# A change to a kernel

A Trainium2 kernel in raw Bass for eight cores. Each change is traced through the code before it is run; then its result is given, and at the end why.

## The inputs

From the reference program:

~~~python
kernel_name = 'mk_prb_d2_jaxref_r8_d1d3a8'
~~~

The reference program's inputs, by name, type and shape, before any split over the cores:

~~~text
L0_attn_x: float32 [4, 1024, 128]
L0_attn_WQ: float32 [128, 128]
L0_attn_WK: float32 [128, 128]
L0_attn_WO: float32 [128, 128]
L0_attn_Winv: float32 [128, 128]
L0_attn_U_b: float32 [128, 64]
L0_attn_V_b: float32 [128, 64]
L0_attn_W_b: float32 [128, 64]
L0_attn_bias_b: float32 [128]
L0_attn_U_t: float32 [128, 64]
L0_attn_V_t: float32 [128, 64]
L0_attn_W_t: float32 [128, 64]
L0_attn_X_t: float32 [128, 64]
L0_attn_bias_t: float32 [128]
L0_attn_alpha_bi: float32 []
L0_attn_alpha_tri: float32 []
L0_ffn_W1: float32 [8, 128, 512]
L0_ffn_b1: float32 [8, 512]
L0_ffn_W2: float32 [8, 256, 128]
L0_ffn_b2: float32 [8, 128]
L0_ffn_Wr: float32 [128, 8]
L0_ffn_br: float32 [8]
L1_attn_c_attn_w: float32 [128, 384]
L1_attn_c_attn_b: float32 [384]
L1_attn_c_proj_w: float32 [128, 128]
L1_attn_c_proj_b: float32 [128]
L1_ffn_w_freq_real: float32 [128, 128]
L1_ffn_w_freq_imag: float32 [128, 128]
L1_ffn_bias: float32 [128]
~~~

## The kernel

This version passes the check below. Parts that the changes do not touch are left out, as marked.

~~~python
from contextlib import ExitStack
import numpy as np
import concourse.bass as bass
from concourse import mybir
F32 = mybir.dt.float32
F32R = mybir.dt.float32r
ALU = mybir.AluOpType
ACT = mybir.ActivationFunctionType
AX = mybir.AxisListType
B, T, D, R = 4, 1024, 128, 64
E, HF = 8, 256
NH, HD = 16, 8
ST = 4
# ... lines 14 to 17 left out
HALVES = N_CORES // B
P = 128
OWN = T // HALVES
NO = OWN // P
NG = OWN // ST
NTL = NO + 1
# ... lines 24 to 31 stand in the diff
SCALE = float(np.float32(1) / np.sqrt(np.float32(HD)))
LN1 = (slice(0, 3), slice(3, NX))
KW = 2 * NG + P
HG = 4
# ... lines 36 to 38 left out
PARTS = ("local", "own", "other")
EARLY = dict(ident=P, Wr=E, br=E, desc=E, flag=1, nflag=1, otherm=1, low=2)
PACK0 = dict(Winv=D, WO=D, WQ=D, WK=D, vb=3 * R, wb=3 * R, ub=2 * R, ut=R, xt=R, bias_b=1, bias_t=1, al_bi=1,
             al_tri=1, al_rows=1, b1=2 * HF // P * E)
PACK1 = dict(wrep=2 * NH * 32, wv=D, wf=2 * D, dft=3 * D, cproj=D, bqk=2 * HG, bv=D)
def columns(pack):
    at, out = 0, {}
    for name, n in pack.items():
        out[name] = slice(at, at + n)
        at += n
    return out, at
class Chain:
    def __init__(self, eng, sem):
        self.eng, self.sem, self.n = eng, sem, 0
    def __call__(self, ins):
        self.n += 1
        ins.then_inc(self.sem, 1)
        self.eng.wait_ge(self.sem, self.n)
# ... lines 57 to 102 left out
DVE_PIECE = PIECE[0, 2]
# ... lines 104 to 117 left out
        self.before = dict.fromkeys("VKANMSPOTYUF", 0)
# ... lines 119 to 123 left out
        return sum(self.before[k] for k in MISC)
# ... lines 125 to 130 left out
def build(nc, a, out):
    with ExitStack() as ctx:
        def sb(name, shape, dt=F32):
            return ctx.enter_context(nc.sbuf_tensor(name, shape, dt))
        def sem(name):
            return ctx.enter_context(nc.semaphore(name))
        banks = ctx.enter_context(nc.psum_tensor("banks", [P, 8, 512], F32))
        bank = [banks[:, i, :] for i in range(8)]
        (early_at, early_n), (pack0_at, pack0_n), (pack1_at, pack1_n) = columns(EARLY), columns(PACK0), columns(PACK1)
        x = sb("x_tok", [P, NX, D])
        early, pack0, pack1 = sb("early", [P, early_n]), sb("pack0", [P, pack0_n]), sb("pack1", [P, pack1_n])
        experts = sb("experts", [P, E, 2 * HF + 2 * D])
        bias2, rcount = sb("bias2", [2, 2 * D]), sb("rcount", [P, TOK])
        e_ = {k: early[:, v] for k, v in early_at.items()}
        w = {k: pack0[:, v] for k, v in pack0_at.items()}
        w1 = {k: pack1[:, v] for k, v in pack1_at.items()}
        ident = e_["ident"]
        b1 = w["b1"].rearrange("p (k e) -> p k e", e=E)
        stats, ln = sb("stats", [P, NX, 6]), sb("ln", [P, 7, NX])
        moments = sb("moments", [P, NX, 2])
        power, warm = sb("power", [P, NX]), sb("warm", [P, 1])
        xst, gsum = sb("xst", [P, NX, D]), sb("gsum", [P, 3, D])
        ones = sb("ones", [P, 512])
        xnT, z, zs = sb("xnT", [P, TOK]), sb("z", [P, TOK]), sb("zs", [P, TOK])
        carry = sb("carry", [P, 2])
        xh, xl = sb("xh", [P, TOK], F32R), sb("xl", [P, TOK], F32R)
        W1s = sb("W1s", [P, 2 * E, 2 * HF], F32R)
        KE = GH * TOK // (2 * HF)
        W1h, W1l = ([W1s[:, (k * KE + e) if e < KE else 2 * KE + k * (E - KE) + e - KE, :] for e in range(E)]
                    for k in range(2))
        LQ, LK, UB, UTb = sb("LQ", [P, 3 * R]), sb("LK", [P, 4 * R]), sb("UB", [P, D]), sb("UTb", [R + E + 1, D])
        woT, bb = sb("woT", [P, D]), sb("bb", [P, 2])
        lg, gt, gs = sb("lg", [P, NTL, E]), sb("gt", [P, 3, NTL, E]), sb("gs", [P, 4, NTL])
        w9 = sb("w9", [P, NTL, E + 1])
        CW = max(hi - lo for lo, hi in CHUNKS) * P
        sa, sB, sc, tc = sb("sa", [P, CW]), sb("sB", [P, CW]), sb("sc", [R, CW]), sb("tc", [R, CW])
        triw = sb("triw", [R + E + 1, TOK])
        UT, b2a, tri, w9T = UTb[0:R, :], UTb[R:, :], triw[0:R, :], triw[R:, :]
        sil, actT = sb("sil", [P, 2, CW]), sb("actT", [P, 2, 2, CW])
        identr = sb("identr", [P, P], F32R)
        xn2, xn2T = sb("xn2", [P, NTL, D]), sb("xn2T", [P, TOK])
        xn2h, xn2l = sb("xn2h", [P, TOK], F32R), sb("xn2l", [P, TOK], F32R)
# ... lines 173 to 177 left out
        mstr, mloc = sb("mstr", [P, OWN]), sb("mloc", [P, P])
        mstr_r, mloc_r = sb("mstr_r", [P, OWN], F32R), sb("mloc_r", [P, P], F32R)
# ... lines 180 to 185 left out
        qs, ks, qm = sb("qs", [P, HG, OWN], F32R), sb("ks", [P, 2, TOK], F32R), sb("qm", [P, 2, PW], F32R)
        kz0 = sb("kz", [P, GH, TOK], F32R)
# ... lines 188 to 192 left out
        free = experts[:, :, :].rearrange("p e n -> p (e n)")
        pT = free[:, 0:8 * 512].rearrange("p (u q) -> p u q", u=8)
        onum = free[:, 8 * 512:9 * 512].rearrange("p (u q) -> p u q", u=2)
        on = free[:, 9 * 512:10 * 512].rearrange("p (t d) -> p t d", t=NO)
        oT = free[:, 10 * 512:11 * 512].rearrange("p (k q) -> p k q", k=PAIRS)
        xo_in, xh_ready, xn2h_ready = sem("xo_in"), sem("xh_ready"), sem("xn2h_ready")
        x_in, early_in, pack0_in, pack1_in = sem("x_in"), sem("early_in"), sem("pack0_in"), sem("pack1_in")
        small_in, rcount_in = sem("small_in"), sem("rcount_in")
        expert_in = [sem(f"expert_in{e}") for e in range(E)]
        g_chain, d_chain = sem("g_chain"), sem("d_chain")
        g_const, mask_ready, warm_ready = sem("g_const"), sem("mask_ready"), sem("warm_ready")
        var_ready, root_ready = sem("var_ready"), sem("root_ready")
        ln_ready, xn_ready, xno_ready, gsum_ready = sem("ln_ready"), sem("xn_ready"), sem("xno_ready"), sem("gsum_ready")
        xT_ps, gT_ps, xT_ready, xl_ready = sem("xT_ps"), sem("gT_ps"), sem("xT_ready"), sem("xl_ready")
        scan_ready, z_ready = sem("scan_ready"), sem("z_ready")
        set1_ps, set1_sb, set2_ps, set2_sb = sem("set1_ps"), sem("set1_sb"), sem("set2_ps"), sem("set2_sb")
        bb_ready, g_ps, g_sb = sem("bb_ready"), sem("g_ps"), sem("g_sb")
        lg_ps, dif_ready, tanh_ready, w9_ready = sem("lg_ps"), sem("dif_ready"), sem("tanh_ready"), sem("w9_ready")
        w9_ps, w9T_ready, lg_used = sem("w9_ps"), sem("w9T_ready"), sem("lg_used")
        r_ps, r_act, r_dve = sem("r_ps"), sem("r_act"), sem("r_dve")
        w1h_ready, w1l_ready, w1l1_ready = sem("w1h_ready"), sem("w1l_ready"), sem("w1l1_ready")
        h_ps, sil_ready, h_used = sem("h_ps"), sem("sil_ready"), sem("h_used")
        y_ps, y_used = sem("y_ps"), sem("y_used")
        xn2_ready, xn2_ps, xn2T_ready, xn2l_ready = sem("xn2_ready"), sem("xn2_ps"), sem("xn2T_ready"), sem("xn2l_ready")
        wreph_ready, wrepl_ready, identr_ready = sem("wreph_ready"), sem("wrepl_ready"), sem("identr_ready")
        m_ps, m_used = sem("m_ps"), {b: sem(f"m_used{b}") for b in FILLS_OF}
        hp_ready = sem("hp_ready")
        qk_ready, k_rows, kz_clear = sem("qk_ready"), [sem(f"k_rows{g}") for g in range(HG)], sem("kz_clear")
        k0_ready = sem("k0_ready")
        a_ps, a_used, n_hi, n_ready, qm_ready = sem("a_ps"), sem("a_used"), sem("n_hi"), sem("n_ready"), sem("qm_ready")
        v_ready, s_ps, p_ready, p_used = sem("v_ready"), sem("s_ps"), sem("p_ready"), sem("p_used")
        on_ready, rd_ready, on_done = sem("on_ready"), sem("rd_ready"), sem("on_done")
        oT_ready, f_ps, out_ready, out_done = sem("oT_ready"), sem("f_ps"), sem("out_ready"), sem("out_done")
        block = ctx.enter_context(nc.Block())
        cols = [slice(lo * P, hi * P) for lo, hi in CHUNKS]
        width = [(hi - lo) * P for lo, hi in CHUNKS]
        def sub(c, t):
            return slice((t - CHUNKS[c][0]) * P, (t - CHUNKS[c][0] + 1) * P)
# ... lines 231 to 237 left out
        def pair(p):
            return slice(p * PW, (p + 1) * PW)
        def misc_full(eng, wk):
            eng.wait_ge(m_ps, wk.fills() + 1)
# ... lines 242 to 252 stand in the diff
                        PIECE[g, m] for m, v in enumerate(PIECES[g]) if v[0] == "K")):
                    sp.wait_ge(*converted(wk.piece()))
                    if g >= KZ:
                        sp.wait_ge(s_ps, (g - KZ + 1) * PAIRS * SETS)
                    n = TOK if g else PIECES[0][1][2]
                    for r in range(GH):
                        rows = slice(32 * r, 32 * r + 32)
                        sp.dma_start(kz[g % KZ][rows, r, 0:n].bitcast(F32),
                                     ks[rows, g % 2, 0:n].bitcast(F32)).then_inc(k_rows[g], 16)
            wk = Walk()
            sp.wait_ge(kz_clear, 1)
            wk.run(layer1, EARLY_STEPS)
            sp.wait_ge(kz_clear, 2)
            wk.run(layer1, GAP_STEPS + STEPS)
            for i in range(2):
                sp.wait_ge(out_ready, i + 1)
                sp.dma_start(out[:, 2 * i:2 * i + 2, :], x[:, 2 * i:2 * i + 2, :]).then_inc(out_done, 16)
            sp.wait_ge(out_done, 2 * 16)
        @block.scalar
        def _(act):
            S = nc.scalar
# ... lines 274 to 280 stand in the diff
            def xn2T_out(c):
                act.wait_ge(xn2l_ready, c + 1)
                S.activation(xn2T[:, cols[c]], bank[X2B[c]][:, 0:width[c]], ACT.Copy).then_inc(xn2T_ready, 1)
            def high(e):
                act.wait_ge(expert_in[e], 16)
                S.activation(W1h[e], experts[:, e, 0:2 * HF], ACT.Copy).then_inc(w1h_ready, 1)
            def xT_out(c):
                act.wait_ge(xl_ready, c + 1)
                S.activation(xnT[:, cols[c]], bank[6 + c][:, 0:width[c]], ACT.Copy).then_inc(xT_ready, 1)
            def xh_out(c):
                act.wait_ge(xT_ps, c + 1)
                S.activation(xh[:, cols[c]], bank[6 + c][:, 0:width[c]], ACT.Copy).then_inc(xh_ready, 1)
            def layer1(wk, kind, g, i):
                if kind == "K":
# ... lines 295 to 308 left out
                    S.activation(hp[piece % SLOTS][:, 0:n], o, ACT.Identity, scale=(lowq[:, :], e_["low"][:, 1:2])[k],
                                 bias=bl[:, k, g:g + 1]).then_inc(hp_ready if piece == DVE_PIECE else m_used[wk.misc()], 1)
                elif kind == "V":
                    misc_full(act, wk)
                    at = 0
                    for lo, hi in V_SLOTS[i]:
                        n = (hi - lo) * D
                        last = S.activation(vaug[:, lo:hi, :, 0:HD], bank[wk.misc()][:, at:at + n]
                                            .rearrange("p (j h e) -> p j h e", h=NH, e=HD), ACT.Copy)
                        at += n
                    last.then_inc(m_used[wk.misc()], 1)
                elif kind == "S":
# ... lines 321 to 324 left out
                    S.activation(pT[:, n % 8, :], bank[score_bank(n)[0]], ACT.Exp,
                                 bias=e_["otherm"] if PARTS[i // 2] == "other" else 0.0).then_inc(p_ready, 1)
                elif kind == "O":
# ... lines 328 to 330 left out
                    S.activation(onum[:, g % 2, :], bank[OB][:, pair(g % PAIRS)], ACT.Copy).then_inc(on_ready, 1)
                elif kind == "T":
                    normalised[g] = (m_used[wk.misc()], wk.of_bank() + 1)
                elif kind == "U":
                    misc_full(act, wk)
                    S.activation(oT[:, g, :], bank[wk.misc()][:, 0:PW], ACT.Copy).then_inc(m_used[wk.misc()], 1)
            normalised, wk = {}, Walk()
            act.wait_ge(g_chain, 1)
            S.activation(warm[:, :], power[:, 0:1], ACT.Silu)
# ... lines 340 to 353 stand in the diff
                    S.activation(xst[:, t, :], x[:, t, :], ACT.Identity, scale=ln[:, 5, t:t + 1],
                                 bias=ln[:, 6, t:t + 1]).then_inc(xno_ready, 1)
                act.wait_ge(early_in, 16)
                S.activation(identr[:, :], ident, ACT.Copy).then_inc(identr_ready, 1)
            def folded():
                act.wait_ge(set2_ps, 1)
                S.activation(LQ[:, :], bank[6][:, 0:3 * R], ACT.Copy)
                S.activation(LK[:, 0:3 * R], bank[6][:, 3 * R:6 * R], ACT.Copy)
                S.activation(LK[:, 3 * R:4 * R], w["xt"], ACT.Copy)
                S.activation(UB[:, :], bank[6][:, 6 * R:6 * R + D], ACT.Identity, scale=w["al_rows"])
                S.activation(UT, bank[7][0:R, 0:D], ACT.Identity, scale=w["al_tri"][0:R, :])
                S.activation(b2a[0:1, :], bank[7][0:1, D:2 * D], ACT.Copy).then_inc(set2_sb, 1)
            def half_difference():
                act.wait_ge(dif_ready, 1)
                S.activation(gs[:, 3, :], gs[:, 2, :], ACT.Tanh, scale=0.5).then_inc(tanh_ready, 1)
            def routing_out():
                act.wait_ge(small_in, 2 * 16)
                act.wait_ge(w9_ps, 1)
                S.activation(w9T[:, 0:512], bank[6][R:R + E + 1, :], ACT.Copy)
                S.activation(w9T[:, 512:TOK], bank[6][R + 32:R + 32 + E + 1, 0:P], ACT.Copy).then_inc(w9T_ready, 1)
            for c in range(2):
                n = width[c]
                for e in range(E):
                    for j in range(2):
                        u = c * 2 * E + 2 * e + j
                        act.wait_ge(h_ps, u + 1)
                        if u >= 2:
# ... lines 381 to 392 stand in the diff
                    if e == R_AT[c]:
                        act.wait_ge(r_ps, c * 5 + 1)
                        if c:
                            act.wait_ge(r_dve, 1)
                        S.activation(sa[:, 0:n], bank[6][:, 0:n], ACT.Copy).then_inc(r_act, 1)
                    if e == R_AT[c] + 1:
                        act.wait_ge(r_ps, c * 5 + 3)
# ... lines 400 to 408 stand in the diff
                        S.activation(wreph[:, :, :, :], wrep, ACT.Copy).then_inc(wreph_ready, 1)
                        act.wait_ge(mask_ready, 1)
                        S.activation(mstr_r[:, :], mstr[:, :], ACT.Copy)
                        S.activation(mloc_r[:, :], mloc[:, :], ACT.Copy).then_inc(identr_ready, 1)
                        S.activation(lowq[:, :], e_["low"][:, 0:1], ACT.Copy, scale=SCALE)
                        S.activation(bl[:, 1, :], w1["bqk"][:, HG:2 * HG], ACT.Identity, scale=e_["low"][:, 1:2])
                        S.activation(bqs[:, :], w1["bqk"][:, 0:HG], ACT.Copy, scale=SCALE).then_inc(identr_ready, 1)
                        act.wait_ge(identr_ready, 3)
                        S.activation(bl[:, 0, :], bqs[:, :], ACT.Identity, scale=e_["low"][:, 0:1]).then_inc(identr_ready, 1)
                    if c == 0 and e == 6:
                        act.wait_ge(g_ps, 1)
                        S.activation(aT[:, :, :], bank[7][:, 0:2 * D].rearrange("p (k n) -> p k n", k=2), ACT.Copy,
                                     scale=1.0 / D).then_inc(g_sb, 1)
                    if c == 1 and e == 0:
                        act.wait_ge(g_ps, 2)
                        S.activation(G[:, :], bank[7][:, 2 * D:3 * D], ACT.Copy).then_inc(g_sb, 1)
# ... lines 425 to 430 left out
            S.activation(ln[:, 4, 0:1], ones[:, 0:1], ACT.Exp)
# ... lines 432 to 436 left out
        def _(pool):
            G_ = nc.gpsimd
            link = Chain(pool, g_chain)
            link(G_.memset(power[:, :], -0.5))
            G_.memset(qm[:, :, :].bitcast(F32), 0.0).then_inc(warm_ready, 1)
            G_.memset(ones[:, :], 1.0)
# ... lines 443 to 445 left out
                pool.wait_ge(var_ready, turn)
                G_.tensor_tensor(ln[:, 2, t], ln[:, 1, t], power[:, t], ALU.pow).then_inc(root_ready, 1)
            def low(e):
                pool.wait_ge(w1h_ready, e + 1)
# ... lines 450 to 469 stand in the diff
                link(G_.memset(mloc[:, :], 0.0))
                G_.affine_select(out=mstr[:, :], in_=mstr[:, :], compare_op=ALU.is_ge, fill=MASK,
                                 base=-(ST - 1), pattern=[[1, OWN]], channel_multiplier=-ST)
                link(G_.affine_select(out=mloc[:, :], in_=mloc[:, :], compare_op=ALU.is_ge, fill=MASK,
# ... lines 474 to 476 left out
                link(last)
# ... lines 478 to 482 left out
            def masks_clear():
                link(G_.memset(mask1[:, :, :], 0.0))
            def masks_global():
                G_.affine_select(out=mask1[:, :, 0:NG], in_=mask1[:, :, 0:NG], compare_op=ALU.is_ge, fill=MASK,
                                 base=-(ST - 1), pattern=[[P, NO], [-ST, NG]], channel_multiplier=1)
                pool.wait_ge(early_in, 16)
                G_.tensor_tensor(mask1[:, :, NG:2 * NG], ones[:, 0:NO * NG].rearrange("p (t k) -> p t k", t=NO),
                                 e_["otherm"].unsqueeze(2).broadcast_to([P, NO, NG]), ALU.mult)
# ... lines 491 to 527 left out
        def _(dve):
            link = Chain(dve, d_chain)
            V = nc.vector
            def variance(t):
                for k in range(t.start, t.stop):
                    last = V.bn_aggr(moments[:, k, :], stats[:, k, :])
                link(last)
                V.tensor_scalar(ln[:, 1, t], moments[:, t, 1], EPS, None, ALU.add).then_inc(var_ready, 1)
            def inverse_sd(t, turn):
# ... lines 537 to 539 left out
                link(V.tensor_tensor(s0, r, r, ALU.mult))
                link(V.scalar_tensor_tensor(out=s0, in0=s0, scalar=-0.5, in1=var, op0=ALU.mult, op1=ALU.mult))
                link(V.scalar_tensor_tensor(out=rstd, in0=s0, scalar=1.5, in1=r, op0=ALU.add, op1=ALU.mult))
                if turn == 2:
                    link(V.scalar_tensor_tensor(out=nmr, in0=mean, scalar=-1.0, in1=rstd, op0=ALU.mult, op1=ALU.mult))
            def normalise(dst, t):
                return V.tensor_scalar(dst[:, t, :], x[:, t, :], moments[:, t, 0:1], ln[:, 5, t:t + 1],
                                       ALU.subtract, ALU.mult)
            def statistics(lo, hi):
                for t in range(lo, hi):
                    last = V.bn_stats(stats[:, t, :], x[:, t, :])
                return last
            def normalise1(c):
                inverse_sd(LN1[c], c + 1)
                dve.sem_inc(ln_ready, 1)
                for t in range(*CHUNKS[c]):
                    last = normalise(xst, t)
                last.then_inc(xn_ready, 1)
            def x_low(c):
                dve.wait_ge(xh_ready, c + 1)
                V.tensor_tensor(xl[:, cols[c]], bank[6 + c][:, 0:width[c]], xh[:, cols[c]].bitcast(F32),
                                ALU.subtract).then_inc(xl_ready, 1)
# ... lines 562 to 576 stand in the diff
                link(V.tensor_tensor(lg[:, :, :], bank[5][:, 3 * D:3 * D + NTL * E].rearrange("p (t e) -> p t e", t=NTL),
                                     e_["br"].unsqueeze(1).broadcast_to(wide), ALU.add))
                dve.sem_inc(lg_used, 1)
                top(lg[:, :, :], gt[:, 0, :, :], gs[:, 0, :], gs[:, 3, :])
            def second_best():
                link(V.scalar_tensor_tensor(out=gt[:, 1, :, :], in0=gt[:, 0, :, :], scalar=-3.0e38, in1=lg[:, :, :],
                                            op0=ALU.mult, op1=ALU.add))
                top(gt[:, 1, :, :], gt[:, 2, :, :], gs[:, 1, :], gs[:, 3, :])
                V.tensor_tensor(gs[:, 2, :], gs[:, 1, :], gs[:, 0, :], ALU.subtract).then_inc(dif_ready, 1)
            wide = [P, NTL, E]
            def top(logits, hot, best, tmp):
                link(V.tensor_reduce(best, logits, AX.X, ALU.max))
                link(V.tensor_tensor(hot, logits, best.unsqueeze(2).broadcast_to(wide), ALU.is_equal))
                link(V.tensor_tensor(hot, hot, e_["desc"].unsqueeze(1).broadcast_to(wide), ALU.mult))
                link(V.tensor_reduce(tmp, hot, AX.X, ALU.max))
                link(V.tensor_tensor(hot, hot, tmp.unsqueeze(2).broadcast_to(wide), ALU.is_equal))
# ... lines 593 to 602 stand in the diff
                V.scalar_tensor_tensor(out=z[:, OWN:TOK], in0=zs[:, OWN:TOK], scalar=carry[:, 1:2],
                                       in1=rcount[:, OWN:TOK], op0=ALU.add, op1=ALU.mult).then_inc(z_ready, 1)
            def routing():
                dve.wait_ge(tanh_ready, 1)
                V.tensor_scalar(gs[:, 0, :], gs[:, 3, :], -0.5, 0.5, ALU.mult, ALU.add)
                link(V.tensor_scalar(gs[:, 1, :], gs[:, 3, :], 0.5, 0.5, ALU.mult, ALU.add))
                V.tensor_tensor(gt[:, 0, :, :], gt[:, 0, :, :], gs[:, 0, :].unsqueeze(2).broadcast_to(wide), ALU.mult)
                link(V.tensor_tensor(gt[:, 2, :, :], gt[:, 2, :, :], gs[:, 1, :].unsqueeze(2).broadcast_to(wide), ALU.mult))
                V.tensor_tensor(w9[:, :, 1:E + 1], gt[:, 0, :, :], gt[:, 2, :, :], ALU.add).then_inc(w9_ready, 1)
            def statistics2(c, lo, hi):
                dve.wait_ge(y_used, c * E + E)
                return statistics(lo, hi)
            def normalise2(c):
                for t in range(*CHUNKS[c]):
                    last = normalise(xn2, t)
                last.then_inc(xn2_ready, 1)
            def tokens_low(c):
                dve.wait_ge(xn2h_ready, c + 1)
                V.tensor_tensor(xn2l[:, cols[c]], bank[X2B[c]][:, 0:width[c]], xn2h[:, cols[c]].bitcast(F32),
                                ALU.subtract).then_inc(xn2l_ready, 1)
            def weigh(c, e):
                k = c * E + e
                dve.wait_ge(w9_ready, 1)
                dve.wait_ge(y_ps, k + 1)
                if k:
                    dve.wait_ge(y_used, k)
                for t in range(*CHUNKS[c]):
                    last = V.scalar_tensor_tensor(out=x[:, t, :], in0=bank[4 + e % 2][:, sub(c, t)],
                                                  scalar=w9[:, t, e + 1:e + 2], in1=x[:, t, :],
                                                  op0=ALU.mult, op1=ALU.add)
                last.then_inc(y_used, 1)
            for c, (lo, hi) in enumerate(CHUNKS):
                n = width[c]
                for e in range(E):
                    for j in range(2):
                        u = c * 2 * E + 2 * e + j
                        dve.wait_ge(sil_ready, u + 1)
                        if u == 4:
                            dve.wait_ge(y_ps, 1)
                        V.scalar_tensor_tensor(out=actT[:, e % 2, j, 0:n], in0=bank[2 * (u % 2) + 1][:, 0:n],
                                               scalar=b1[:, 2 + j, e:e + 1], in1=sil[:, u % 2, 0:n],
# ... lines 644 to 657 stand in the diff
                        V.tensor_tensor(sB[:, 0:n], sa[:, 0:n], bank[7][:, 0:n], ALU.mult).then_inc(r_dve, 1)
                    if e == R_AT[c] + 1:
                        dve.wait_ge(r_ps, c * 5 + 4)
                        dve.wait_ge(r_act, c * 2 + 2)
                        V.tensor_tensor(tc[:, 0:n], sc[:, 0:n], bank[7][0:R, 0:n], ALU.mult).then_inc(r_dve, 1)
                        dve.wait_ge(r_dve, c * 4 + 2)
                        V.tensor_tensor(tri[:, cols[c]], tc[:, 0:n], bank[7][R:2 * R, 0:n], ALU.mult).then_inc(r_dve, 1)
                    if e == R_AT[c] + 2:
                        dve.wait_ge(r_ps, c * 5 + 5)
                        dve.wait_ge(y_used, c * E + e - 1)
                        V.tensor_tensor(x[:, lo:hi, :], x[:, lo:hi, :],
                                        bank[7][:, 0:n].rearrange("p (t d) -> p t d", d=D), ALU.add).then_inc(r_dve, 1)
                        dve.wait_ge(r_dve, c * 4 + 4)
                    if c * E + e >= 2:
                        weigh(*((c, e - 1) if e else (0, E - 1)))
                    if c and e == 0:
                        statistics2(0, 0, 1)
                    if c and e == 1:
                        link(statistics2(0, 1, CHUNKS[0][1]))
                    if c and e == LN2_AT - 3:
                        variance(slice(*CHUNKS[0]))
# ... lines 679 to 685 left out
            def layer1(wk, kind, g, i):
                if kind == "K" and wk.piece() == DVE_PIECE:
# ... lines 688 to 690 left out
                    for r in range(GH):
                        rows = slice(32 * r, 32 * r + 32)
                        V.scalar_tensor_tensor(out=kz[0][rows, r, lo:hi], in0=bank[wk.misc()][rows, 0:n],
                                                      scalar=w1["bqk"][rows, HG + g:HG + g + 1],
                                                      in1=hp[DVE_PIECE % SLOTS][rows, 0:n].bitcast(F32),
                                                      op0=ALU.add, op1=ALU.subtract).then_inc(k0_ready, 1)
                    dve.wait_ge(k0_ready, GH)
                    dve.sem_inc(m_used[wk.misc()], 1)
                elif kind == "Y":
                    lo, hi = CHUNKS[0] if i == 0 else (CHUNKS[1][0], NO)
                    misc_full(dve, wk)
                    V.tensor_tensor(x[:, lo:hi, :], x[:, lo:hi, :],
                                    bank[wk.misc()][:, 0:(hi - lo) * D].rearrange("p (t d) -> p t d", d=D),
                                    ALU.add).then_inc(m_used[wk.misc()], 1)
# ... lines 705 to 719 left out
                elif kind == "N":
# ... lines 721 to 723 left out
                    V.tensor_scalar(hi, top4, -1.0, None, ALU.mult).then_inc(n_hi, 1)
                    dve.wait_ge(n_hi, g + 1)
                    V.scalar_tensor_tensor(out=lo, in0=top4, scalar=-1.0, in1=hi.bitcast(F32),
                                           op0=ALU.mult, op1=ALU.subtract).then_inc(n_ready, 1)
                elif kind == "M":
# ... lines 729 to 731 left out
                    V.tensor_tensor(qm[:, g % 2, :], bank[wk.misc()][:, 0:PW],
                                    qs[:, g // PAIRS, pair(g % PAIRS)].bitcast(F32), ALU.add).then_inc(qm_ready, 1)
                    dve.wait_ge(qm_ready, g + 1)
                    dve.sem_inc(m_used[wk.misc()], 1)
                elif kind == "T":
# ... lines 737 to 742 left out
                    V.tensor_tensor(on[:, 2 * p:2 * p + 2, heads * GH * HD:(heads + 1) * GH * HD]
                                    .rearrange("p t (r e) -> p t r e", r=GH),
                                    sums[:, :, :, 0:HD], inv.broadcast_to([P, 2, GH, HD]),
                                    ALU.mult).then_inc(m_used[wk.misc()], 1)
                elif kind == "F":
# ... lines 748 to 751 left out
                    V.tensor_tensor(x[:, tiles, :], x[:, tiles, :],
                                    bank[AB[g][0]][:, 0:PW].rearrange("p (t d) -> p t d", d=D),
                                    ALU.add).then_inc(out_ready, 1)
            added, wk = [], Walk()
            wk.run(layer1, EARLY_STEPS)
            link(statistics2(1, *CHUNKS[1]))
            variance(slice(*CHUNKS[1]))
            wk.run(layer1, GAP_STEPS)
            inverse_sd(slice(*CHUNKS[1]), 4)
# ... lines 761 to 764 left out
        def _(pe):
            def mm(o, l, r_, first=True, last=True, **k):
                return pe.matmul(o, l, r_, start=first, stop=last, **k)
            cos, sin, nsin = (w1["dft"][:, k * D:(k + 1) * D] for k in range(3))
            real, imag = (w1["wf"][:, k * D:(k + 1) * D] for k in range(2))
            def transposes1(c):
                pe.wait_ge(xn_ready, c + 1)
                for t in range(*CHUNKS[c]):
                    last = pe.transpose(bank[6 + c][:, sub(c, t)], xst[:, t, :], ident)
                last.then_inc(xT_ps, 1)
            def warm_up(n):
# ... lines 776 to 788 stand in the diff
                    last = mm(bank[5][:, 3 * D + t * E:3 * D + (t + 1) * E], xnT[:, t * P:(t + 1) * P], e_["Wr"])
                last.then_inc(lg_ps, 1)
            def folded():
                pe.wait_ge(xl_ready, 2)
                pe.wait_ge(set1_sb, 1)
                pe.wait_ge(bb_ready, 2)
                mm(bank[6][:, 0:3 * R], w["WQ"], w["vb"])
                mm(bank[6][:, 3 * R:6 * R], w["WK"], w["wb"])
                mm(bank[6][:, 6 * R:6 * R + D], w["ub"], woT[:, :])
                mm(bank[7][0:R, 0:D], w["ut"], woT[:, :])
# ... lines 799 to 806 stand in the diff
                for j in range(2):
                    u = c * 2 * E + 2 * e + j
                    if u >= 2:
                        pe.wait_ge(h_used, u - 1)
# ... lines 811 to 818 stand in the diff
                pe.wait_ge(h_used, c * 2 * E + 2 * e + 2)
                if c * E + e >= 2:
                    pe.wait_ge(y_used, c * E + e - 1)
                for t in range(lo, hi):
                    for j in range(2):
                        last = mm(bank[4 + e % 2][:, sub(c, t)], actT[:, e % 2, j, sub(c, t)],
                                  experts[:, e, 2 * HF + j * D:2 * HF + (j + 1) * D], j == 0, j == 1)
                last.then_inc(y_ps, 1)
            def transposes2(c):
# ... lines 828 to 830 left out
                for t in range(*CHUNKS[c]):
                    last = pe.transpose(bank[X2B[c]][:, sub(c, t)], xn2[:, t, :], ident)
                last.then_inc(xn2_ps, 1)
            def layer1(wk, kind, g, i):
                heads, p = g // PAIRS, g % PAIRS
                tiles = [slice(k * P, (k + 1) * P) for k in range(NO)]
# ... lines 837 to 943 left out
                elif kind == "Y":
                    lo, hi = CHUNKS[0] if i == 0 else (CHUNKS[1][0], NO)
# ... lines 946 to 948 left out
                    for t in range(lo, hi):
                        mm(o[:, tiles[t - lo]], ones[0:2, 0:P], bias2[:, 0:D], t == lo, False, skip_group_check=True)
                        last = mm(o[:, tiles[t - lo]], xn2T[:, tiles[t]], G[:, :], False, True, skip_group_check=True)
                    last.then_inc(m_ps, 1)
                elif kind == "U":
                    pe.wait_ge(*normalised[UNITS - PAIRS + g])
                    for t in range(2):
                        last = pe.transpose(o[:, tiles[t]], on[:, 2 * g + t, :], ident)
# ... lines 957 to 960 left out
                    pe.wait_ge(a_used, 2 * GH * UNITS)
                    for t in range(2):
                        last = mm(bank[AB[g][0]][:, tiles[t]], oT[:, g, tiles[t]], w1["cproj"])
                    last.then_inc(f_ps, 1)
# ... lines 965 to 977 stand in the diff
                            pe.wait_ge(z_ready, 2)
                        else:
                            pe.wait_ge(r_dve, 4)
                            pe.wait_ge(g_sb, 2)
                        mm(bank[6][:, 0:n], LQ[:, 0:2 * R], xc).then_inc(r_ps, 1)
                        mm(bank[7][:, 0:n], LK[:, 0:2 * R], zc).then_inc(r_ps, 1)
                    if e == R_AT[c] + 1:
                        pe.wait_ge(r_act, c * 2 + 1)
                        mm(bank[6][0:R, 0:n], LQ[:, 2 * R:3 * R], xc).then_inc(r_ps, 1)
                        if c == 0:
                            pe.wait_ge(w9_ready, 1)
                            for t in range(NTL):
                                row, at = (R, t * P) if t < 4 else (R + 32, 0)
                                last = mm(bank[6][row:row + E + 1, at:at + P], w9[:, t, :], ident)
                            last.then_inc(w9_ps, 1)
                        pe.wait_ge(r_dve, c * 4 + 1)
                        mm(bank[7][:, 0:n], LK[:, 2 * R:4 * R], zc).then_inc(r_ps, 1)
                    if e == R_AT[c] + 2:
# ... lines 996 to 1001 left out
                            last = mm(bank[7][:, s], triw[:, t * P:(t + 1) * P], UTb[:, :], False, True)
                        last.then_inc(r_ps, 1)
                    if c == 1 and e == QK_AT:
                        pe.wait_ge(r_dve, 8)
# ... lines 1006 to 1020 stand in the diff
                        mm(bank[7][:, 0:D], real, cos, True, False)
                        mm(bank[7][:, 0:D], imag, sin, False, True)
                        mm(bank[7][:, D:2 * D], imag, cos, True, False)
# ... lines 1024 to 1035 left out
def constants(half):
    k = np.arange(P)
    low = np.zeros((P, 2))
    low[:, 0] = k % 32 // HD == 2
    low[:, 1] = k % 32 // HD == 1
    angle = 2.0 * np.pi * ((k[:, None] * k[None, :]) % D) / D
    own = 1.0 / (half * OWN + np.arange(1, OWN + 1))
    other = 1.0 / ((1 - half) * OWN + ST * np.arange(1, NG + 1))
    made = dict(ident=np.eye(P), desc=np.tile(np.arange(E, 0, -1), (P, 1)), flag=np.full((P, 1), half),
                nflag=np.full((P, 1), 1 - half), otherm=np.full((P, 1), 0.0 if half else MASK), low=low,
                dft=np.concatenate([np.cos(angle), np.sin(angle), -np.sin(angle)], 1),
                rcount=np.tile(np.concatenate([own, other]), (P, 1)))
# ... lines 1048 to 1052 left out
def kernel(**inputs):
# ... lines 1054 to 1059 left out
    sp = {n[7:]: v for n, v in a.items() if n.startswith("L1_ffn_")}
# ... lines 1061 to 1066 left out
    pack0 = dict(Winv=l0["Winv"], WO=l0["WO"], WQ=l0["WQ"], WK=l0["WK"],
                 vb=np.concatenate([l0["V_b"], l0["V_b"], l0["V_t"]], 1),
                 wb=np.concatenate([l0["W_b"], l0["W_b"], l0["W_t"]], 1),
                 ub=np.concatenate([l0["U_b"], l0["U_b"]], 1), ut=l0["U_t"], xt=l0["X_t"],
                 bias_b=l0["bias_b"], bias_t=l0["bias_t"], al_bi=rows(l0["alpha_bi"]), al_tri=rows(l0["alpha_tri"]),
                 al_rows=np.concatenate([np.ones((R, 1), np.float32), rows(l0["alpha_bi"])[R:]]),
                 b1=ff["b1"].reshape(E, 2 * HF // P, P).transpose(2, 1, 0))
# ... lines 1074 to 1079 left out
    experts = np.concatenate([ff["W1"], ff["W2"].reshape(E, 2, P, D).transpose(0, 2, 1, 3).reshape(E, P, 2 * D)], 2)
    bias2 = np.stack([np.tile(l1["c_proj_b"], 2), np.tile(sp["bias"], 2)])
    maps = []
    for core in range(N_CORES):
        b, half = divmod(core, HALVES)
# ... lines 1085 to 1100 left out
    for core in range(N_CORES):
        b, half = divmod(core, HALVES)
        y[b, half * OWN:(half + 1) * OWN] = got.results[core]["out_dram"].transpose(1, 0, 2).reshape(OWN, D)
    return y
~~~

## The check

Each version is built for the chip and then run in the instruction-level simulator with its race detector on. The run must end, and the outputs must be finite and agree with the reference within bounds. A version can fail by a data race, a semaphore race, a deadlock, NaN or inf, wrong values, a read of memory that it has not written, or a refusal by the build. The simulator fills memory that was never written with NaN and refuses most reads of bytes that still belong to an earlier tile.

## Change 1, to the kernel above

~~~diff
--- before.py
+++ after.py
@@ -24,8 +24,8 @@
 TOK = NTL * P
 NX = NO + ST
 CHUNKS = ((0, 3), (3, 5))
-R_AT = (3, 2)
-WARM = 24
+R_AT = (4, 2)
+WARM = (23, 2)
 LN2_AT = 5
 QK_AT = E - 1
 X2B = (6, 3)
@@ -242,11 +242,13 @@
         @block.sync
         def _(sp):
             sp.dma_start(x[:, LN1[0], :], a["x"][:, LN1[0], :]).then_inc(x_in, 16)
-            sp.dma_start(experts[:, 0, :], a["experts"][0]).then_inc(expert_in[0], 16)
             sp.dma_start(x[:, LN1[1], :], a["x"][:, LN1[1], :]).then_inc(xo_in, 16)
-            sp.dma_start(pack0[:, :], a["pack0"]).then_inc(pack0_in, 16)
-            for e in range(1, E):
+            for e in range(E):
                 sp.dma_start(experts[:, e, :], a["experts"][e]).then_inc(expert_in[e], 16)
+                if e == 1:
+                    sp.dma_start(pack0[:, :], a["pack0"]).then_inc(pack0_in, 16)
+                if e == 3:
+                    sp.dma_start(rcount[:, :], a["rcount"]).then_inc(rcount_in, 16)
             sp.dma_start(pack1[:, :], a["pack1"]).then_inc(pack1_in, 16)
             def layer1(wk, kind, g, i):
                 if kind == "K" and wk.piece() == (PIECE[0, 1] if g == 0 else max(
@@ -274,7 +276,6 @@
             act.dma_start(early[:, :], a["early"]).then_inc(early_in, 16)
             act.dma_start(UTb[R + 1:, :], a["b2"]).then_inc(small_in, 16)
             act.dma_start(bias2[:, :], a["bias2"]).then_inc(small_in, 16)
-            act.dma_start(rcount[:, :], a["rcount"]).then_inc(rcount_in, 16)
             def xn2_out(c):
                 act.wait_ge(xn2_ps, c + 1)
                 S.activation(xn2h[:, cols[c]], bank[X2B[c]][:, 0:width[c]], ACT.Copy).then_inc(xn2h_ready, 1)
@@ -340,14 +341,16 @@
             high(0)
             xh_out(0)
             high(1)
-            act.wait_ge(pack0_in, 16)
-            S.activation(bb[:, 0:1], w["bias_b"], ACT.Identity, scale=w["al_bi"], bias=w["bias_b"]).then_inc(bb_ready, 1)
-            act.wait_ge(set1_ps, 1)
-            S.activation(w["vb"][:, R:2 * R], bank[4][:, 0:R], ACT.Copy)
-            S.activation(w["wb"][:, R:2 * R], bank[4][:, R:2 * R], ACT.Copy)
-            S.activation(woT[:, :], bank[4][:, 2 * R:2 * R + D], ACT.Copy).then_inc(set1_sb, 1)
-            act.wait_ge(bb_ready, 1)
-            S.activation(bb[:, 1:2], w["bias_t"], ACT.Identity, scale=w["al_tri"], bias=bb[:, 0:1]).then_inc(bb_ready, 1)
+            xT_out(0)
+            def weights_out():
+                act.wait_ge(pack0_in, 16)
+                S.activation(bb[:, 0:1], w["bias_b"], ACT.Identity, scale=w["al_bi"], bias=w["bias_b"]).then_inc(bb_ready, 1)
+                act.wait_ge(set1_ps, 1)
+                S.activation(w["vb"][:, R:2 * R], bank[4][:, 0:R], ACT.Copy)
+                S.activation(w["wb"][:, R:2 * R], bank[4][:, R:2 * R], ACT.Copy)
+                S.activation(woT[:, :], bank[4][:, 2 * R:2 * R + D], ACT.Copy).then_inc(set1_sb, 1)
+                act.wait_ge(bb_ready, 1)
+                S.activation(bb[:, 1:2], w["bias_t"], ACT.Identity, scale=w["al_tri"], bias=bb[:, 0:1]).then_inc(bb_ready, 1)
             def others():
                 act.wait_ge(ln_ready, 2)
                 for t in range(NTL, NX):
@@ -381,12 +384,15 @@
                             act.wait_ge(h_used, u - 1)
                         S.activation(sil[:, u % 2, 0:n], bank[2 * (u % 2)][:, 0:n], ACT.Silu,
                                      bias=b1[:, j, e:e + 1]).then_inc(sil_ready, 1)
-                        if u == 0:
-                            xT_out(0)
                         if u == 1:
                             xh_out(1)
                             xT_out(1)
+                            high(2)
+                        if u == 2:
+                            weights_out()
                     if c == 0 and e == 1:
+                        others()
+                    if c == 0 and e == 2:
                         folded()
                     if c == 0 and e == 2:
                         half_difference()
@@ -400,9 +406,7 @@
                         S.activation(sc[:, 0:n], bank[6][0:R, 0:n], ACT.Copy).then_inc(r_act, 1)
                         if c == 0:
                             routing_out()
-                    if c == 0 and e == 0:
-                        others()
-                    if c == 0 and e + 2 < E:
+                    if c == 0 and 0 < e < E - 2:
                         high(e + 2)
                     if c == 0 and e == E - 1:
                         act.wait_ge(pack1_in, 16)
@@ -450,20 +454,20 @@
                 G_.tensor_tensor(W1l[e], experts[:, e, 0:2 * HF], W1h[e].bitcast(F32),
                                  ALU.subtract).then_inc(w1l_ready, 1)
             root(LN1[0], 1)
-            pool.wait_ge(xn_ready, 1)
             low(0)
             root(LN1[1], 2)
+            low(2)
             pool.wait_ge(xn_ready, 2)
             pool.wait_ge(xno_ready, ST - 1)
             G_.tensor_tensor(gsum[:, 0, :], xst[:, NO, :], xst[:, NO + 1, :], ALU.add)
             link(G_.tensor_tensor(gsum[:, 1, :], xst[:, NO + 2, :], xst[:, NO + 3, :], ALU.add))
             G_.tensor_tensor(gsum[:, 2, :], gsum[:, 0, :], gsum[:, 1, :], ALU.add).then_inc(gsum_ready, 1)
-            low(2)
             low(3)
+            low(4)
             pool.wait_ge(rcount_in, 16)
             pool.wait_ge(scan_ready, 1)
             G_.tensor_tensor(z[:, 0:OWN], zs[:, 0:OWN], rcount[:, 0:OWN], ALU.mult).then_inc(z_ready, 1)
-            for e in range(4, E):
+            for e in range(5, E):
                 low(e)
             def masks_transposed():
                 G_.memset(mstr[:, :], 0.0)
@@ -562,15 +566,15 @@
             dve.wait_ge(x_in, 16)
             link(statistics(*CHUNKS[0]))
             variance(LN1[0])
+            dve.wait_ge(xo_in, 16)
+            statistics(CHUNKS[0][1], NX - 1)
             normalise1(0)
-            dve.wait_ge(xo_in, 16)
-            statistics(CHUNKS[1][0], NX - 2)
+            link(statistics(NX - 1, NX))
+            variance(LN1[1])
             x_low(0)
-            link(statistics(NX - 2, NX))
-            variance(LN1[1])
+            normalise1(1)
             dve.wait_ge(w1h_ready, 2)
             V.tensor_tensor(W1l[1], experts[:, 1, 0:2 * HF], W1h[1].bitcast(F32), ALU.subtract).then_inc(w1l1_ready, 1)
-            normalise1(1)
             def best_one():
                 dve.wait_ge(lg_ps, 2)
                 dve.wait_ge(early_in, 16)
@@ -593,10 +597,11 @@
             def running_sums():
                 dve.wait_ge(gT_ps, 1)
                 dve.wait_ge(g_const, 1)
-                link(V.tensor_tensor_scan(zs[:, OWN:TOK], ones[:, 0:NG], bank[5][:, 0:P], 0.0, ALU.mult, ALU.add))
+                link(V.tensor_tensor_scan(zs[:, OWN:TOK], ones[:, 0:NG], bank[7][:, 3 * D:4 * D], 0.0, ALU.mult, ALU.add))
                 link(V.tensor_tensor(carry[:, 0:1], zs[:, TOK - 1:TOK], e_["flag"], ALU.mult))
                 V.tensor_tensor_scan(zs[:, 0:OWN], ones[:, 0:OWN], xnT[:, 0:OWN], carry[:, 0:1],
                                      ALU.mult, ALU.add).then_inc(scan_ready, 1)
+            def others_mean():
                 dve.wait_ge(scan_ready, 1)
                 link(V.tensor_tensor(carry[:, 1:2], zs[:, OWN - 1:OWN], e_["nflag"], ALU.mult))
                 dve.wait_ge(rcount_in, 16)
@@ -644,14 +649,16 @@
                                                op0=ALU.add, op1=ALU.mult).then_inc(h_used, 1)
                         if u == 1:
                             x_low(1)
-                        if u == 1:
+                        if u == 3:
                             best_one()
-                        if u == 3:
+                            second_best()
+                        if u == 5:
+                            routing()
+                            weigh(0, 0)
+                        if u == 7:
                             running_sums()
-                            second_best()
-                    if c == 0 and e == 2:
-                        routing()
-                        weigh(0, 0)
+                        if u == 8:
+                            others_mean()
                     if e == R_AT[c]:
                         dve.wait_ge(r_ps, c * 5 + 2)
                         dve.wait_ge(r_act, c * 2 + 1)
@@ -776,13 +783,15 @@
                 for _ in range(n):
                     mm(bank[3], qm[:, 0, 0:P], qm[:, :, :])
             pe.wait_ge(warm_ready, 1)
-            warm_up(WARM)
+            warm_up(WARM[0])
             pe.wait_ge(early_in, 16)
             transposes1(0)
-            pe.wait_ge(pack0_in, 16)
-            mm(bank[4][:, 0:R], w["Winv"], w["wb"][:, 0:R])
-            mm(bank[4][:, R:2 * R], w["Winv"], w["vb"][:, 0:R])
-            pe.transpose(bank[4][:, 2 * R:2 * R + D], w["WO"], ident).then_inc(set1_ps, 1)
+            warm_up(WARM[1])
+            def inverses():
+                pe.wait_ge(pack0_in, 16)
+                mm(bank[4][:, 0:R], w["Winv"], w["wb"][:, 0:R])
+                mm(bank[4][:, R:2 * R], w["Winv"], w["vb"][:, 0:R])
+                pe.transpose(bank[4][:, 2 * R:2 * R + D], w["WO"], ident).then_inc(set1_ps, 1)
             def logits(c):
                 pe.wait_ge(xT_ready, c + 1)
                 for t in range(*CHUNKS[c]):
@@ -799,8 +808,8 @@
                 mm(bank[7][0:1, D:2 * D], bb[:, 1:2], woT[:, :]).then_inc(set2_ps, 1)
             def others_sum():
                 pe.wait_ge(gsum_ready, 1)
-                pe.wait_ge(lg_used, 1)
-                pe.transpose(bank[5][:, 0:P], gsum[:, 2, :], ident).then_inc(gT_ps, 1)
+                pe.wait_ge(set2_sb, 1)
+                pe.transpose(bank[7][:, 3 * D:4 * D], gsum[:, 2, :], ident).then_inc(gT_ps, 1)
             def hidden(c, e):
                 n = width[c]
                 pe.wait_ge(*((w1l1_ready, 1) if e == 1 else (w1l_ready, e + 1 - (e > 1))))
@@ -811,8 +820,11 @@
                     for half in range(2):
                         o, hcols = bank[2 * (u % 2) + half][:, 0:n], slice(half * HF + j * P, half * HF + (j + 1) * P)
                         mm(o, W1h[e][:, hcols], xh[:, cols[c]], True, False)
-                        mm(o, W1h[e][:, hcols], xl[:, cols[c]], False, False)
-                        last = mm(o, W1l[e][:, hcols], xh[:, cols[c]], False, True)
+                        mm(o, W1l[e][:, hcols], xh[:, cols[c]], False, False)
+                    pe.wait_ge(xl_ready, c + 1)
+                    for half in range(2):
+                        o, hcols = bank[2 * (u % 2) + half][:, 0:n], slice(half * HF + j * P, half * HF + (j + 1) * P)
+                        last = mm(o, W1h[e][:, hcols], xl[:, cols[c]], False, True)
                     last.then_inc(h_ps, 1)
             def down(c, e):
                 lo, hi = CHUNKS[c]
@@ -965,13 +977,15 @@
             values, normalised, turned, wk = [], {}, {}, Walk()
             for c, (lo, hi) in enumerate(CHUNKS):
                 n, xc, zc = width[c], xnT[:, cols[c]], z[:, cols[c]]
-                pe.wait_ge(xl_ready, c + 1)
+                pe.wait_ge(xh_ready, c + 1)
                 for e in range(E):
                     hidden(c, e)
-                    if c == 0 and e < 2:
-                        logits(e)
                     if c == 0 and e == 0:
                         transposes1(1)
+                        inverses()
+                    if c == 0 and e == 1:
+                        logits(0)
+                        logits(1)
                     if e == R_AT[c]:
                         if c == 0:
                             pe.wait_ge(set2_sb, 1)
@@ -1006,15 +1020,15 @@
                         pe.wait_ge(xn2T_ready, 1)
                         pe.wait_ge(wrepl_ready, 1)
                         wk.run(layer1, EARLY_STEPS)
-                    if c == 0 and e == 2:
-                        pe.wait_ge(scan_ready, 1)
                     if c == 0 and e == 1:
                         pe.wait_ge(set1_sb, 1)
+                    if c == 0 and e == 2:
+                        folded()
+                        pe.wait_ge(lg_used, 1)
+                    if c == 0 and e == 3:
+                        others_sum()
                     if e or c:
                         down(*((c, e - 1) if e else (0, E - 1)))
-                    if c == 0 and e == 1:
-                        others_sum()
-                        folded()
                     if c == 0 and e == 6:
                         pe.wait_ge(pack1_in, 16)
                         pe.wait_ge(r_dve, 4)
~~~

### Trace

1. The hunks in order.
 - Constants: `R_AT` becomes (4, 2) and `WARM` becomes (23, 2).
 - Sync queue: `pack0` is issued after expert 1, `rcount` after expert 3.
 - ACT start: the `rcount` DMA leaves the ACT queue. The `pack0_in` wait, `bb`, and the copies of bank 4 move into `weights_out()`; `xT_out(0)` comes earlier.
 - ACT loop: `high(2)` at u=1, `weights_out()` at u=2, `others()` at e=1, `folded()` at e=2, `high(3..7)` at e=1..5.
 - Pool: the `xn_ready` 1 wait goes; low order is 0, 2, gsum, 3, 4, z, 5..7.
 - DVE: statistics and `normalise1` reordered; the scan reads bank 7 columns 384:512; `others_mean` is split off; calls go to u=3, 5, 7, 8.
 - PE: `inverses()` is deferred, `gT` goes to bank 7, `hidden` is split around `xl_ready`, the logits move to e=1, `folded` to e=2, `others_sum` to e=3, and the `scan_ready` wait goes.

2. Constants. PE at e=4 waits `set2_sb` 1 and `z_ready` 2. At e=6 the third R stage now shares an iteration with the block that waits `pe.wait_ge(r_dve, 4)`. Does that cycle? DVE's fourth `r_dve` needs `r_ps` 5 and `y_used` 5. `y_used` 5 is `weigh(0,4)`, on `y_ps` 5, from `down(0,4)` at PE e=5. PE issues `r_ps` 5 before the block. No cycle. Lines 996 to 1001 are left out.

3. Warm-up. `warm_up(2)` writes bank 3 from `qm`, covered by `warm_ready`. Hidden u=1 later uses bank 3 on the same engine, and matmuls complete in program order.

4. ACT start. `xT_out(0)` waits `xl_ready` 1. DVE's `x_low(0)` waits `xh_ready` 1, which ACT gave just before in `xh_out(0)`. This progresses.

5. The removed `act.wait_ge(pack0_in, 16)` needs a list of what it guarded. `w["bias_b"]`, `w["al_bi"]`, `w["vb"]` and `woT` moved with it. But PACK0 also contains `b1=2 * HF // P * E`, and `b1 = w["b1"].rearrange(...)` is a view of `pack0`. The reader is
 `S.activation(sil[:, u % 2, 0:n], bank[2 * (u % 2)][:, 0:n], ACT.Silu, bias=b1[:, j, e:e + 1])`.
 At u=0 its printed waits are `act.wait_ge(h_ps, u + 1)` and, for u>=2 only, `h_used`. `weights_out()` runs under `if u == 2:`, after the Silu of u=2. So ACT reads b1 at u=0, 1 and 2 before its own `pack0_in` wait.

6. Does `h_ps` 1 carry `pack0_in` by another engine? PE before u=0 waits `warm_ready`, `early_in`, `xn_ready` 1, `xh_ready` 1, `w1l_ready` 1, and `xl_ready` 1 inside u=0. Its only printed early `pack0_in` wait is in `inverses()`, called after `hidden(0, 0)`; both u=0 and u=1 are inside that call. `w1l_ready` 1 comes from Pool's `low(0)` on `w1h_ready` 1, from `expert_in[0]`. `xl_ready` 1 comes from DVE, through `x_in`, `xo_in`, `root_ready`, `xh_ready`. `xh_ready` 1 comes from `xT_ps` 1. None reaches `pack0_in`. ACT has also passed `expert_in[1]`, but that is a different DMA.

7. Could queue order help? `pack0` is issued on SP after expert 1, so `expert_in[1]` says nothing of it. The Trainium skill's DMA page says only the completion semaphore's full count means data landed, and that completion is not FIFO per issuing engine. So the DMA write of `pack0` and the ACT read at u=0 have no order.

8. DVE's reader: `scalar=b1[:, 2 + j, e:e + 1]` at u=0 waits `sil_ready` 1. That came after the Silu, and formerly carried the `pack0_in` wait. Now it does not. A second unordered read of `b1`. From u=2, PE's `inverses()` precedes `h_ps` 3, so that Silu is covered through PE; the open reads are u=0 and u=1.

9. ACT loop, counts. `w1h_ready`: 0, 1, 2 at u=1, then 3 at e=1. Pool `low(2)` waits 3, given after `xT_out(1)`. That needs `xl_ready` 2, from `x_low(1)` at DVE u=1, needing `xh_ready` 2, from `transposes1(1)` and `xn_ready` 2, whose root 2 is placed before `low(2)`. Closed. `others()` yields three `xno_ready`; Pool waits ST-1 = 3.

10. Pool. `w1l_ready` order is 0, 2, 3, 4, so PE at e=2, 3, 4 waits 2, 3, 4, matching. The scan wait after `low(4)` needs DVE u=7, which needs h_ps 8 with `low(3)` only. No cycle.

11. DVE statistics. 3..6, then 7 with `link`, precede `variance(LN1[1])`; links inside `normalise1(0)` also lie between. At u=3 `best_one` waits `lg_ps` 2, issued at PE e=1 after `xT_ready` 2. At u=5 `routing` waits tanh, from ACT after `folded()`; `set2_ps` follows hidden(0,2) with only `xl_ready`, `set1_sb` and `bb_ready` pending. Closed by these waits.

12. PE banks. The new bank 7 transpose waits `set2_sb`, the last read of bank 7 by ACT. The scan reader finishes before the R matmul at e=4, through `z_ready` 2. `down(0,1)` writes bank 5 after `lg_used` 1, so the removed `scan_ready` wait there is not missed. `down(0,0)` writes bank 4 after `set1_sb`. In the split `hidden`, the two open groups are in different banks, so the start flag of the second does not clear the first's bits.

13. Weighing. The rest closes as printed. The bias read of `b1` at ACT u=0 is unordered with the DMA write into `pack0` on every schedule, and DVE repeats it. If the DMA is late, the same bytes would be unwritten NaN memory; that depends on timing, with expert 1, `high(1)` and `xT_out(0)` just before. The missing order itself does not depend on timing. The forecast is that the race detector reports a data race on `pack0`, with a read of unwritten memory as the alternative.

Verdict before the run: it fails with a data race (chance of passing: 4 in 100).

### Result

The version failed with a data race.

~~~text
RaceCondition: Single-core race (core 0)
READ(pack0) without proper synchronization with prior op WRITE(pack0) that updates pack0_in to 16, but this READ only waited on pack0_in >= 0. The prior op is SDMA packets on HWDGE queue of SP (qSPDynamicHW) engines 0,1,2,3,4,5,6,7,8,9,10,11,12,13,14,15 (#4 on engine 0).
Prior Instruction I-56 :  SP DMACopy out=[dt.float32@pack0_set:[[1189, 128], [1, 1189]]] in=[dt.float32@pack0_dram_set:[[1189, 128], [1, 1189]]] queue=qSPDynamicHW mode=Copy oob_is_err=True cce_op=AluOpType.bypass single_packet=False ant_dge_precooked=True  update:S[pack0_in]+=16
Current Instruction I-109 : ACT Activation wait:S[h_ps]>=1 out=[dt.float32@sil_set:[[768, 128], [1, 384]]] in=[dt.float32@banks_set:[[4096, 128], [1, 384]], dt.float32@pack0_set+1157:[[1189, 128], [1, 1]], 1, 0] func=ActivationFunctionType.Silu  update:S[sil_ready]++1
~~~

## Trying a fix

Steps 5 to 8 found this: I-109, the Silu of u=0 behind `h_ps` 1, reads `b1` at `pack0_set+1157` while I-56 may still write it. One wait on `pack0_in` 16 ahead of the loop covers the Silus and, through `sil_ready`, the DVE reads.

~~~diff
--- before.py
+++ after.py
@@ -343,6 +343,6 @@
             high(1)
             xT_out(0)
+            act.wait_ge(pack0_in, 16)
             def weights_out():
-                act.wait_ge(pack0_in, 16)
                 S.activation(bb[:, 0:1], w["bias_b"], ACT.Identity, scale=w["al_bi"], bias=w["bias_b"]).then_inc(bb_ready, 1)
                 act.wait_ge(set1_ps, 1)
~~~

ACT passes `pack0_in` 16 after `xT_out(0)` and before every Silu, `weights_out()` included; DVE inherits it through `sil_ready` 1. The `pack0` DMA is issued on SP behind no semaphore wait, so no cycle arises, and no count changes. The moved work, banks 4 to 7 and the low-part order close as recounted. A second fault behind left-out lines is the remaining risk, and it weighs little. Chance of passing: 90 in 100.

The patched version passed the check.

The run confirms the cure in the simulator; the patched version was not run on a chip. No order beyond the reads' need is added. ACT's own deferral to u=2 is given up, so `high(2)` waits for `pack0` too; `inverses()` stays deferred. The wait could stand at u=0 in the loop instead. The forecast's "before every Silu" is false: the Silu into `warm` comes earlier, but reads no `pack0`.

## Why change 1 failed

The rule is in the Trainium skill's DMA page: only the full 16 means that the data has landed. In the kernel that passed, ACT and PE each waited for `pack0` before their loops, and ACT's `sil_ready` carried that order to DVE. A chip could read a stale bias here and compute wrong values, depending on timing (not run).

The trace in hindsight. The forecast of a data race on `pack0` was right, by the true cause. Step 5 decided it, by listing what the moved wait had guarded and finding `b1` inside `pack0`. Steps 6 and 7 closed the indirect routes.

Step 12 is false where it calls `set2_sb` "the last read of bank 7 by ACT": ACT reads bank 7 again for `aT` and `G`. `set2_sb` marks the last ACT read before that transpose, so its conclusion holds.

Step 8's DVE read was a real second exposure; the patched version orders it through `sil_ready`. Step 2 left lines 996 to 1001 open. The pass of the patched version, which keeps the other edits, supports the deadlock and bank checks in the simulator only.

To carry over. When a wait on a packed buffer is moved later, list every view of that buffer, bias and scalar operands included, and check that each reader on each engine still comes after some wait for the load's full count.
